# A change to a kernel

A Trainium2 kernel in raw Bass. Each change is traced through the code before it is run; then its result is given, and at the end why.

## The inputs

From the reference program:

~~~python
kernel_name = 'mk_decoder_postln_d2_seqx_r8_98fb0b'
~~~

The reference program's inputs, by name, type and shape:

~~~text
x: float32 [8, 128, 512]
ctx_4096: float32 [8, 128, 512]
mask_1x1xSxS2_ff0: float32 [1, 1, 128, 128]
L0_attn_w_down: float32 [128, 512]
L0_attn_b_down: float32 [128]
L0_attn_w_up: float32 [512, 128]
L0_attn_b_up: float32 [512]
L0_attn_gate1: float32 []
L0_attn_hy_in_w: float32 [552, 128]
L0_attn_hy_conv_w: float32 [288, 1, 7]
L0_attn_hy_conv_b: float32 [288]
L0_attn_hy_dt_bias: float32 [4]
L0_attn_hy_A_log: float32 [4]
L0_attn_hy_D: float32 [4]
L0_attn_hy_fcD_w: float32 [4, 256]
L0_attn_hy_norm_w: float32 [256]
L0_attn_hy_out_w: float32 [128, 256]
L0_xattn_Wq: float32 [1536, 512]
L0_xattn_Wk: float32 [384, 512]
L0_xattn_Wv: float32 [384, 512]
L0_xattn_Wo: float32 [512, 1536]
L0_ffn_gate_w: int32 [512, 1792]
L0_ffn_gate_z: int32 [4, 1792]
L0_ffn_gate_s: float32 [4, 1792]
L0_ffn_up_w: int32 [512, 1792]
L0_ffn_up_z: int32 [4, 1792]
L0_ffn_up_s: float32 [4, 1792]
L0_ffn_down_w: int32 [1792, 512]
L0_ffn_down_z: int32 [14, 512]
L0_ffn_down_s: float32 [14, 512]
L1_attn_w_qkv: float32 [1536, 512]
L1_attn_b_qkv: float32 [1536]
L1_attn_w_out: float32 [512, 512]
L1_attn_b_out: float32 [512]
L1_xattn_Wq: float32 [4096, 512]
L1_xattn_Wk: float32 [1024, 512]
L1_xattn_Wv: float32 [1024, 512]
L1_xattn_Wo: float32 [512, 4096]
L1_xattn_q_norm_w: float32 [128]
L1_xattn_k_norm_w: float32 [128]
L1_ffn_W: float32 [512, 512]
L1_ffn_b: float32 [512]
L1_ffn_A: float32 [8, 16, 512]
L1_ffn_B: float32 [8, 512, 16]
L1_ffn_router_W: float32 [8, 512]
L1_ffn_router_b: float32 [8]
~~~

## The kernel

This version passes the check below. Parts that the changes do not touch are left out, as marked.

~~~python
import math
from contextlib import ExitStack
import numpy as np
import concourse.bass as bass
from concourse import mybir
from concourse.alu_op_type import AluOpType as ALU
FP32 = mybir.dt.float32
F32R = mybir.dt.float32r
INT32 = mybir.dt.int32
ACT = mybir.ActivationFunctionType
AX = mybir.AxisListType.X
P = 128
B, S, D = 8, 128, 512
KC = D // P
TOK = B * S
HALF = 512
# ... lines 17 to 19 left out
def raw(ap):
    return ap.bitcast(FP32)
class Memory:
    def __init__(self, sb):
        self.xtok = sb("xtok", [P, B, D])
        self.xT_hi = sb("xT_hi", [P, KC, TOK], F32R)
        self.xT_lo = sb("xT_lo", [P, KC, TOK], F32R)
        self.cT_hi = sb("cT_hi", [P, KC, TOK], F32R)
        self.cT_lo = sb("cT_lo", [P, KC, TOK], F32R)
        self.ident, self.ones = sb("ident", [P, P]), sb("ones", [P, P])
# ... lines 30 to 32 left out
        self.norm_bank = None
class Chain:
# ... lines 35 to 40 left out
    def end(self):
        assert self.n == self.per, (self.n, self.per)
def three(pe, out, a_hi, a_lo, b_hi, b_lo, first, last):
    pe.matmul(out, a_hi, b_hi, start=first, stop=False)
    pe.matmul(out, a_lo, b_hi, start=False, stop=False)
    return pe.matmul(out, a_hi, b_lo, start=False, stop=last)
# ... lines 47 to 49 left out
def norm_vector(dve, m, s, transposed=True):
    for b in range(B):
        dve.bn_stats(m.stats[:, b, :], m.xtok[:, b, :]).then_inc(s["stats"], 1)
    dve.wait_ge(s["stats"], B)
    for b in range(B):
        dve.bn_aggr(m.meanvar[:, b, :], m.stats[:, b, :]).then_inc(s["aggr"], 1)
    dve.wait_ge(s["aggr"], B)
    dve.tensor_scalar(m.var[:, :], m.meanvar[:, :, 1], LN_EPS, None, ALU.add).then_inc(s["var"], 1)
    dve.wait_ge(s["rstd"], 1)
    for b in range(B + 2):
        if b < B:
            dve.tensor_scalar(m.xtok[:, b, :], m.xtok[:, b, :], m.meanvar[:, b, 0:1], m.rstd[:, b:b + 1],
                              ALU.subtract, ALU.mult).then_inc(s["x"], 1)
        if transposed and b >= 2:
            t = b - 2
            dve.wait_ge(s["hi"], t + 1)
            dve.tensor_tensor(m.xT_lo[:, :, t * P:(t + 1) * P], m.norm_bank[t % 2][:, :].rearrange("p (c n) -> p c n", c=KC),
                              raw(m.xT_hi[:, :, t * P:(t + 1) * P]), ALU.subtract).then_inc(s["lo"], 1)
def norm_gpsimd(pool, m, s):
    pool.wait_ge(s["var"], 1)
    pool.tensor_tensor(m.rstd[:, :], m.var[:, :], m.minus_half[:, 0:B], ALU.pow).then_inc(s["rstd"], 1)
def norm_tensor(pe, m, s):
    for b in range(B):
        pe.wait_ge(s["x"], b + 1)
        if b >= 2:
            pe.wait_ge(s["lo"], b - 1)
        for c in range(KC):
            last = pe.transpose(m.norm_bank[b % 2][:, c * P:(c + 1) * P], m.xtok[:, b, c * P:(c + 1) * P], m.ident[:, :])
        last.then_inc(s["turned"], 1)
def norm_scalar(act, m, s):
    for b in range(B):
        act.wait_ge(s["turned"], b + 1)
        act.activation(m.xT_hi[:, :, b * P:(b + 1) * P], m.norm_bank[b % 2][:, :].rearrange("p (c n) -> p c n", c=KC),
                       ACT.Copy).then_inc(s["hi"], 1)
# ... lines 84 to 91 left out
def hydra_stage(nc, m, io, sem):
    with ExitStack() as ctx:
        def sb(name, shape, dt=FP32):
            return ctx.enter_context(nc.sbuf_tensor("hy_" + name, shape, dt))
        def pb(name, n=HALF):
            return ctx.enter_context(nc.psum_tensor("hy_" + name, [P, n], FP32))
# ... lines 98 to 113 left out
        gate = sb("gate", [P, 1])
# ... lines 115 to 122 left out
        sp = [sb(f"sp{i}", [P, L * 2 * NH]) for i in range(6)]
# ... lines 124 to 137 left out
        bank = [pb(f"bank{i}") for i in range(6)]
# ... lines 139 to 145 left out
        with nc.Block() as block:
            @block.sync
            def _(sp_):
# ... lines 149 to 167 left out
            def _(pool):
# ... lines 169 to 197 left out
            def _(pe):
# ... lines 199 to 264 left out
            def _(act):
# ... lines 266 to 275 left out
                with act.Fori(0, LAYERS) as i:
# ... lines 277 to 295 left out
                    for t in range(L):
                        act.wait_ge(s["y_tr"], L * i + t + 1)
                        for c in range(2):
                            act.activation(yT[:, c, t * P:(t + 1) * P], bank[2 + t % 2][:, c * P:(c + 1) * P], ACT.Copy,
                                           scale=norm_w[:, c:c + 1]).then_inc(s["y_T"], 1)
# ... lines 301 to 304 left out
            def _(dve):
# ... lines 306 to 309 left out
                pre = Chain(dve, s["alpha"])
# ... lines 311 to 317 left out
                with dve.Fori(0, LAYERS) as i:
# ... lines 319 to 371 left out
                    for t in range(L + 1):
# ... lines 373 to 379 left out
                        if t:
                            dve.wait_ge(s["y_mm"], L * i + t)
                            dve.tensor_tensor(yz[:, t - 1, :], bank[(t - 1) % 2][:, 0:DIN], z_act[:, t - 1, :], ALU.mult).then_inc(s["yz"], 1)
# ... lines 383 to 387 left out
                dve.wait_ge(ld["up"], 48)
                dve.scalar_tensor_tensor(m.xtok[:, :, :], m.xtok[:, :, :], 2.0, bc(b_up[:, :], 1, [P, B, D]), ALU.mult, ALU.add).then_inc(s["xres"], 1)
                for h in range(2):
                    cols = slice(h * HALF, (h + 1) * HALF)
                    dve.wait_ge(s["u"], 2 * LAYERS + h + 1)
                    pre.step(dve.tensor_scalar(x_mid[:, cols], x_mid[:, cols], mix[:, 0:1], None, ALU.mult))
                    dve.scalar_tensor_tensor(hm[:, cols], uT[:, cols], mix[:, 1:2], x_mid[:, cols], ALU.mult, ALU.add).then_inc(s["mixed"], 1)
                dve.wait_ge(s["xres"], 1)
                for b in range(B):
                    dve.wait_ge(s["up_mm"], b + 1)
                    dve.tensor_tensor(m.xtok[:, b, :], m.xtok[:, b, :], bank[b % 2][:, :], ALU.add).then_inc(s["resid"], 1)
def cross0_stage(nc, m, io, sem):
    G, HD, Q = 4, 96, 4
    ROW, BLOCKS = 32, 3
    FEATS = G * HD
    KEYS = 2 * P
    UNITS = Q * B
    CTX_ITEMS = B + 2 * BLOCKS
    FILLS = UNITS
    PIECES_Q, PIECES_O = KC, BLOCKS
    STEPS = UNITS + 4
    with ExitStack() as ctx:
        def sb(name, shape, dt=FP32):
            return ctx.enter_context(nc.sbuf_tensor("xa0_" + name, shape, dt))
        def pb(name, n=HALF):
            return ctx.enter_context(nc.psum_tensor("xa0_" + name, [P, n], FP32))
        SLOT = KC * FEATS
        raw_k, raw_v = (m.pre[:, n * SLOT:(n + 1) * SLOT].rearrange("p (c n) -> p c n", c=KC) for n in range(2))
        raw_q = raw_k
        raw_o = m.pre[:, SLOT:2 * SLOT].rearrange("p (j n) -> p j n", j=BLOCKS)
        wide_hi, wide_lo = (sb(n, [P, 2, SLOT], F32R) for n in ("wide_hi", "wide_lo"))
        k_hi, k_lo, v_hi, v_lo = (w[:, n, :].rearrange("p (c n) -> p c n", c=KC) for n in range(2) for w in (wide_hi, wide_lo))
        q0_hi, q0_lo = (sb(n, [P, SLOT], F32R) for n in ("q_hi", "q_lo"))
        spare_hi, spare_lo = (x[:, 0:3, :].rearrange("p c n -> p (c n)") for x in (m.cT_hi, m.cT_lo))
        out_hi, out_lo = (x[:, 2 * TOK:2 * TOK + 2 * BLOCKS * P].rearrange("p (a n) -> p a n", a=2) for x in (spare_hi, spare_lo))
        kT = sb("kT", [P, BLOCKS, B, KEYS])
        v = sb("v", [P, B, 2, FEATS])
        qT = sb("qT", [P, 2, BLOCKS, 2 * P])
        prob = sb("prob", [P, 3, Q, KEYS])
        prT = sb("prT", [P, 2 * Q, P])
        peak, total, inv = (sb(n, [P, 3, Q]) for n in ("peak", "total", "inv"))
        score = pb("score", 4 * HALF)
        score4 = score[:, :].rearrange("p (r n) -> p r n", r=4)
        turn = pb("turn", 2 * HALF)
# ... lines 432 to 438 stand in the diff
        def wq(i):
            hi, lo = (q0_hi, q0_lo) if i % 2 == 0 else (spare_hi, spare_lo)
            return [w[:, 0:SLOT].rearrange("p (c n) -> p c n", c=KC) for w in (hi, lo)]
        def wo(i):
            return [w[:, 1 - i % 2, :].rearrange("p (j n) -> p j n", j=BLOCKS) for w in (wide_hi, wide_lo)]
        def mixed(w, c):
            return w[:, c, :].rearrange("p (g j f) -> p j g f", g=G, j=BLOCKS)
        def blocks(w, c):
            return w[:, c, :].rearrange("p (j g f) -> p j g f", g=G, j=BLOCKS)
# ... lines 448 to 451 left out
        with nc.Block() as block_:
            @block_.sync
            def _(sp):
                src = io["wq0"].rearrange("(c p) (g i n) -> p c g i n", p=P, g=G, i=Q)
                out = io["wo0"].rearrange("(g i j f) n -> f g i j n", g=G, i=Q, j=BLOCKS)
                for i in range(Q):
                    if i == 0:
                        sp.wait_ge(s["k_lo"], KC)
                    else:
                        sp.wait_ge(s["split_q"], PIECES_Q * i)
                    for g in range(G):
                        sp.dma_start(raw_q[:, :, g * HD:(g + 1) * HD], src[:, :, g, i, :]).then_inc(s["ld_q"], 16)
                    if i == 0:
                        sp.wait_ge(s["v_lo"], 1)
                    else:
# ... lines 467 to 472 stand in the diff
                    one = m.ones[:, 0:1].unsqueeze(2).unsqueeze(2).to_broadcast(list(src.shape)) if len(src.shape) == 4 else \
                        bc(m.ones[:, 0:1], 2, [P, 1, src.shape[2]])
                    pool.tensor_tensor(hi, src, one, ALU.mult).then_inc(s["hi"], 1)
                    pool.wait_ge(s["hi"], n)
                    pool.tensor_tensor(lo, src, raw(hi), ALU.subtract).then_inc(done, 1)
                def split_q(i, c):
                    if c == 0:
                        pool.wait_ge(s["ld_q"], 16 * G * (i + 1))
                        if i == 1:
                            pool.wait_ge(s["pre_mm"], CTX_ITEMS)
                        if i >= 2:
                            pool.wait_ge(s["q_mm"], B * (i - 1))
                    hi, lo = wq(i)
                    split(mixed(raw_q, c), blocks(hi, c), blocks(lo, c), s["split_q"], (PIECES_Q + PIECES_O) * i + c + 1)
                def split_o(i, j):
                    if j == 0:
                        pool.wait_ge(s["ld_o"], 16 * G * (i + 1))
                        if i < 2:
                            pool.wait_ge(s["pre_mm"], CTX_ITEMS + (B if i == 0 else B + 2 * BLOCKS))
                        else:
                            pool.wait_ge(s["rows"], B * (i - 1))
                    hi, lo = wo(i)
                    split(raw_o[:, j:j + 1, :], hi[:, j:j + 1, :], lo[:, j:j + 1, :], s["split_o"],
                          (PIECES_Q + PIECES_O) * i + PIECES_Q + j + 1)
                norm_gpsimd(pool, m, n0)
                for c in range(PIECES_Q):
                    split_q(0, c)
                for j in range(PIECES_O):
                    split_o(0, j)
                for t in range(STEPS):
                    u = t - 3
                    if UNITS - B <= u < UNITS:
                        batch_rstd(pool, m, n1, u % B)
                    if t < UNITS:
                        pool.wait_ge(s["inv"], t + 1)
                        pool.tensor_tensor(prob[:, t % 3, :, :], prob[:, t % 3, :, :], bc(inv[:, t % 3, :], 2, [P, Q, KEYS]),
# ... lines 509 to 516 left out
            def _(pe):
                def keys(out, x_hi, x_lo, j, h):
                    cols = slice(h * HALF, (h + 1) * HALF)
# ... lines 520 to 522 left out
                def values_of(out, x_hi, x_lo, b):
                    cols = slice(b * P, (b + 1) * P)
# ... lines 525 to 527 left out
                def queries(f, out):
                    p = f // 2
                    i, cols = p // 4, slice(p % 4 * 2 * P, (p % 4 + 1) * 2 * P)
                    if f % (2 * 4) == 0:
                        pe.wait_ge(s["split_q"], PIECES_Q * (i + 1))
                    hi, lo = wq(i)
# ... lines 534 to 565 left out
                def scores(u):
# ... lines 567 to 573 left out
                    for j in range(BLOCKS):
                        for r in range(G):
                            part = slice(r * ROW, (r + 1) * ROW)
# ... lines 577 to 602 left out
                def out_rows(u):
                    i = u // B
                    pe.wait_ge(s["out_lo"], u + 1)
                    pe.wait_ge(s["q"], min(u + 6, FILLS))
                    if u % B == 0:
                        pe.wait_ge(s["split_o"], PIECES_O * (i + 1))
                    if u:
                        pe.wait_ge(s["add"], u)
                    hi, lo = wo(i)
                    for j in range(BLOCKS):
                        cols = slice(j * P, (j + 1) * P)
                        last = three(pe, rows[:, :], out_hi[:, u % 2, cols], out_lo[:, u % 2, cols], hi[:, j, :], lo[:, j, :],
                                     j == 0, j == BLOCKS - 1)
                    last.then_inc(s["rows"], 1)
# ... lines 617 to 641 left out
            def _(act):
# ... lines 643 to 707 left out
            def _(dve):
                dve.wait_ge(s["v_hi"], 1)
                dve.tensor_tensor(v_lo, raw_v, raw(v_hi), ALU.subtract).then_inc(s["v_lo"], 1)
                for c in range(KC):
                    dve.wait_ge(s["k_hi"], c + 1)
                    dve.tensor_tensor(blocks(k_lo, c), mixed(raw_k, c), raw(blocks(k_hi, c)), ALU.subtract).then_inc(s["k_lo"], 1)
# ... lines 714 to 730 left out
                        dve.tensor_tensor(m.xtok[:, b, :], m.xtok[:, b, :], rows[:, :], ALU.add).then_inc(s["add"], 1)
# ... lines 732 to 748 left out
def cross1_stage(nc, m, io, sem):
    G, HD, Q = 8, 128, 4
    UNITS = G * B
    QW, KW = Q * HD, 2 * HD
    PIECES_Q, PIECES_KV, PIECES_O = 4, 2, 4
    STEPS = UNITS + 4
    with ExitStack() as ctx:
        def sb(name, shape, dt=FP32):
            return ctx.enter_context(nc.sbuf_tensor("xa1_" + name, shape, dt))
        def pb(name):
            return ctx.enter_context(nc.psum_tensor("xa1_" + name, [P, HALF], FP32))
# ... lines 760 to 767 left out
        v_hi, v_lo = (sb(n, [P, 3, HD], F32R) for n in ("v_hi", "v_lo"))
        prob = sb("prob", [P, 2, Q, S])
        pr_hi, pr_lo = (sb(n, [P, Q, S], F32R) for n in ("pr_hi", "pr_lo"))
        peak, total, inv = (sb(n, [P, 2, Q]) for n in ("peak", "total", "inv"))
        out_hi, out_lo = (sb(n, [P, 2, Q, S], F32R) for n in ("out_hi", "out_lo"))
        qp, kvp, qt, kt, score, turn, mixed, rows = (pb(n) for n in ("qp", "kvp", "qt", "kt", "score", "turn", "mixed", "rows"))
# ... lines 774 to 778 left out
        with nc.Block() as block:
            @block.sync
            def _(sp):
# ... lines 782 to 803 left out
            def _(pool):
                def split(src, hi, lo, done, n):
                    one = bc(m.ones[:, 0:1], 2, [P, src.shape[1], src.shape[2]])
                    pool.tensor_tensor(hi, src, one, ALU.mult).then_inc(s["hi"], 1)
# ... lines 808 to 816 left out
                def split_q(g, i):
# ... lines 818 to 823 left out
                def split_o(g, i):
# ... lines 825 to 856 left out
            def _(pe):
                def project_kv(u):
                    g, b = u // B, u % B
                    cols = slice(b * P, (b + 1) * P)
# ... lines 861 to 871 left out
                def project_q(u):
                    g, b = u // B, u % B
                    cols = slice(b * P, (b + 1) * P)
# ... lines 875 to 916 left out
                def out_rows(u):
                    g = u // B
                    pe.wait_ge(s["out_lo"], u + 1)
                    if u % B == 0:
                        pe.wait_ge(s["split_o"], PIECES_O * (g + 1))
                    if u:
                        pe.wait_ge(s["add"], u)
                    for h in range(Q):
                        last = three(pe, rows[:, :], out_hi[:, u % 2, h, :], out_lo[:, u % 2, h, :],
                                     o_hi[:, g % 2, h, :], o_lo[:, g % 2, h, :], h == 0, h == Q - 1)
                    last.then_inc(s["rows"], 1)
# ... lines 928 to 963 left out
            def _(act):
# ... lines 965 to 1015 left out
            def _(dve):
# ... lines 1017 to 1026 left out
                for t in range(STEPS):
                    u = t - 2
                    if 0 <= u < UNITS:
# ... lines 1030 to 1032 left out
                        dve.reciprocal(inv[:, u % 2, :], total[:, u % 2, :]).then_inc(s["inv"], 1)
                    u = t - 4
                    if 0 <= u:
# ... lines 1036 to 1039 left out
                        dve.tensor_tensor(m.xtok[:, b, :], m.xtok[:, b, :], rows[:, :], ALU.add).then_inc(s["add"], 1)
# ... lines 1041 to 1044 left out
                    if t < UNITS:
# ... lines 1046 to 1048 left out
                        dve.tensor_tensor(v_lo[:, t % 3, :], kvp[:, HD:KW], raw(v_hi[:, t % 3, :]), ALU.subtract).then_inc(s["v_lo"], 1)
                    u = t - 2
                    if 0 <= u < UNITS:
# ... lines 1052 to 1054 left out
                        dve.tensor_tensor(pr_lo[:, :, :].rearrange("p h n -> p (h n)"), turn[:, :],
                                          raw(pr_hi[:, :, :]).rearrange("p h n -> p (h n)"), ALU.subtract).then_inc(s["pr_lo"], 1)
                    if t < UNITS:
# ... lines 1058 to 1060 left out
                        dve.tensor_reduce(ssq[:, 0:Q], qn[:, :, :], AX, ALU.add).then_inc(s["ssq"], 1)
# ... lines 1062 to 1067 left out
                    if 0 <= u < UNITS:
                        dve.wait_ge(s["score"], u + 1)
                        if u >= 2:
                            dve.wait_ge(s["turn"], u - 1)
                        dve.tensor_tensor(prob[:, u % 2, :, :], score[:, :].rearrange("p (h n) -> p h n", h=Q),
                                          bc(mask[:, :], 1, [P, Q, S]), ALU.add).then_inc(s["masked"], 1)
# ... lines 1074 to 1078 left out
                    if u >= UNITS - B:
                        batch_low(dve, m, n4, u % B, kt[:, :])
                    if t < UNITS:
# ... lines 1082 to 1085 left out
                        dve.tensor_tensor(qn[:, :, :], qp[:, :].rearrange("p (h n) -> p h n", h=Q), bc(rs[:, 0:Q], 2, [P, Q, HD]),
                                          ALU.mult).then_inc(s["qn"], 1)
                        dve.tensor_scalar(kn[:, :], kvp[:, 0:HD], rs[:, Q:Q + 1], None, ALU.mult).then_inc(s["kn"], 1)
                    u = t - 2
                    if 0 <= u < UNITS:
                        dve.wait_ge(s["out_hi"], u + 1)
                        if u >= 2:
                            dve.wait_ge(s["rows"], u - 1)
                        dve.tensor_tensor(out_lo[:, u % 2, :, :].rearrange("p h n -> p (h n)"), mixed[:, :],
                                          raw(out_hi[:, u % 2, :, :]).rearrange("p h n -> p (h n)"), ALU.subtract).then_inc(s["out_lo"], 1)
INNER = 1792
# ... lines 1097 to 1256 stand in the diff
AC = AH // HC
def batch_stats(dve, m, s, b):
    dve.bn_stats(m.stats[:, b, :], m.xtok[:, b, :]).then_inc(s["stats"], 1)
    dve.wait_ge(s["stats"], b + 1)
    dve.bn_aggr(m.meanvar[:, b, :], m.stats[:, b, :]).then_inc(s["aggr"], 1)
    dve.wait_ge(s["aggr"], b + 1)
    dve.tensor_scalar(m.var[:, b:b + 1], m.meanvar[:, b, 1:2], LN_EPS, None, ALU.add).then_inc(s["var"], 1)
def batch_rstd(pool, m, s, b):
    pool.wait_ge(s["var"], b + 1)
    pool.tensor_tensor(m.rstd[:, b:b + 1], m.var[:, b:b + 1], m.minus_half[:, 0:1], ALU.pow).then_inc(s["rstd"], 1)
def batch_scale(dve, m, s, b):
    dve.wait_ge(s["rstd"], b + 1)
    dve.tensor_scalar(m.xtok[:, b, :], m.xtok[:, b, :], m.meanvar[:, b, 0:1], m.rstd[:, b:b + 1],
                      ALU.subtract, ALU.mult).then_inc(s["x"], 1)
def batch_turn(pe, m, s, b, bank):
    pe.wait_ge(s["x"], b + 1)
    for c in range(KC):
        last = pe.transpose(bank[:, c * P:(c + 1) * P], m.xtok[:, b, c * P:(c + 1) * P], m.ident[:, :])
    last.then_inc(s["turned"], 1)
def batch_high(act, m, s, b, bank):
    act.wait_ge(s["turned"], b + 1)
    act.activation(m.xT_hi[:, :, b * P:(b + 1) * P], bank.rearrange("p (c n) -> p c n", c=KC), ACT.Copy).then_inc(s["hi"], 1)
def batch_low(dve, m, s, b, bank):
    dve.wait_ge(s["hi"], b + 1)
    dve.tensor_tensor(m.xT_lo[:, :, b * P:(b + 1) * P], bank.rearrange("p (c n) -> p c n", c=KC),
                      raw(m.xT_hi[:, :, b * P:(b + 1) * P]), ALU.subtract).then_inc(s["lo"], 1)
def self_stage(nc, m, io, sem):
    UNITS = B * AC
    PAIR = 2 * P
    ROW = 32
# ... lines 1287 to 1289 left out
    with ExitStack() as ctx:
        def sb(name, shape, dt=FP32):
            return ctx.enter_context(nc.sbuf_tensor("sa_" + name, shape, dt))
        def pb(name, n=HALF):
            return ctx.enter_context(nc.psum_tensor("sa_" + name, [P, n], FP32))
# ... lines 1295 to 1313 left out
        peak, total, inv = (sb(n, [P, 3, HC]) for n in ("peak", "total", "inv"))
        score = pb("score", 4 * HALF)
        score4 = score[:, :].rearrange("p (j n) -> p j n", j=4)
        turn = pb("turn", HC * S)
# ... lines 1318 to 1323 left out
        def pair_qk(pe, p, c, q_out, k_out):
            cols = slice(p * PAIR, (p + 1) * PAIR)
# ... lines 1326 to 1348 left out
        with nc.Block() as block:
            @block.sync
            def _(sp):
                cols = io["w_qkvT"].rearrange("(c p) n -> p c n", p=P)
# ... lines 1353 to 1364 left out
            def _(pool):
# ... lines 1366 to 1369 left out
                pool.tensor_tensor(w_lo[:, :, D:2 * D], raw_k, raw(w_hi[:, :, D:2 * D]), ALU.subtract).then_inc(s["k_lo"], 1)
# ... lines 1371 to 1387 left out
            def _(pe):
# ... lines 1389 to 1422 left out
                def out_rows(b):
                    pe.wait_ge(s["oT_lo"], AC * (b + 1))
                    pe.wait_ge(s["o_lo"], 1)
                    for c in range(AC):
                        last = three(pe, proj[:, :], oT_hi[:, b % 2, c, :], oT_lo[:, b % 2, c, :], wo_hi[:, c, :], wo_lo[:, c, :],
                                     c == 0, c == AC - 1)
                    last.then_inc(s["rows"], 1)
# ... lines 1430 to 1474 left out
            def _(act):
# ... lines 1476 to 1541 left out
            def _(dve):
# ... lines 1543 to 1551 left out
                dve.tensor_copy(wv_hi[:, :, :], raw_v).then_inc(s["v_hi"], 1)
                dve.wait_ge(s["v_hi"], 1)
                dve.tensor_tensor(wv_lo[:, :, :], raw_v, raw(wv_hi[:, :, :]), ALU.subtract).then_inc(s["v_lo"], 1)
# ... lines 1555 to 1563 left out
                        dve.tensor_tensor(m.xtok[:, b, :], m.xtok[:, b, :], proj[:, :], ALU.add).then_inc(s["add"], 1)
# ... lines 1565 to 1597 left out
def lora_stage(nc, m, io, sem):
    with ExitStack() as ctx:
        def sb(name, shape, dt=FP32):
            return ctx.enter_context(nc.sbuf_tensor("lo_" + name, shape, dt))
        def pb(name):
            return ctx.enter_context(nc.psum_tensor("lo_" + name, [P, HALF], FP32))
# ... lines 1604 to 1615 left out
        low = [pb(f"low{i}") for i in range(2)]
        rows = [pb(f"rows{i}") for i in range(2)]
# ... lines 1618 to 1622 left out
        with nc.Block() as block:
            @block.sync
            def _(sp):
# ... lines 1626 to 1636 left out
            def _(pool):
                pool.wait_ge(s["ld_w"], 48)
                pool.wait_ge(s["hi"], 2)
                pool.tensor_tensor(w_lo[:, :, :], w_raw[:, :, :], raw(w_hi[:, :, :]), ALU.subtract).then_inc(s["lo"], 1)
                pool.tensor_tensor(b_lo[:, :], b_raw[:, :], raw(b_hi[:, :]), ALU.subtract).then_inc(s["lo"], 1)
                norm_gpsimd(pool, m, n5)
            @block.tensor
            def _(pe):
# ... lines 1645 to 1649 left out
                pe.wait_ge(s["lo"], 1)
                for n in range(2):
# ... lines 1652 to 1654 left out
                    last.then_inc(s["low"], 1)
                pe.wait_ge(s["wide"], 1)
                pe.matmul(small[:, 64:64 + B], wide[:, :, :].rearrange("b e r -> b (e r)"), m.ident[0:B, 0:B], start=True, stop=True).then_inc(s["route"], 1)
                pe.wait_ge(s["lo"], 2)
                for b in range(B):
# ... lines 1660 to 1665 left out
                    three(pe, rows[b % 2][:, :], t_hi[:, b, :], t_lo[:, b, :], b_hi[:, :], b_lo[:, :], False, True).then_inc(s["rows"], 1)
            @block.scalar
            def _(act):
# ... lines 1669 to 1671 left out
            def _(dve):
                ch = Chain(dve, s["chain"])
                for src, dst in ((m.xT_hi, q_hi), (m.xT_lo, q_lo)):
                    ch.step(dve.tensor_reduce(dst[:, :, :].rearrange("p c b -> p (c b)"),
                                              raw(src[:, :, :]).rearrange("p c (b s) -> p (c b) s", s=S)[:, :, Q_FIRST:Q_END], AX, ALU.add))
# ... lines 1677 to 1679 left out
                dve.tensor_copy(w_hi[:, :, :], w_raw[:, :, :]).then_inc(s["hi"], 1)
                dve.tensor_copy(b_hi[:, :], b_raw[:, :]).then_inc(s["hi"], 1)
# ... lines 1682 to 1691 left out
                dve.wait_ge(s["low"], 2)
                for n in range(2):
                    bs = slice(4 * n, 4 * n + 4)
                    ch.step(dve.tensor_tensor(t[:, bs, :], low[n][:, :].rearrange("p (b s) -> p b s", b=4), bc(route[:, bs], 2, [P, 4, S]), ALU.mult))
                dve.tensor_copy(t_hi[:, :, :], t[:, :, :]).then_inc(s["t_hi"], 1)
                dve.wait_ge(s["t_hi"], 1)
                dve.tensor_tensor(t_lo[:, :, :], t[:, :, :], raw(t_hi[:, :, :]), ALU.subtract).then_inc(s["t_lo"], 1)
                dve.tensor_tensor(m.xtok[:, :, :], m.xtok[:, :, :], bc(bias[:, :], 1, [P, B, D]), ALU.add).then_inc(s["res"], 1)
                dve.wait_ge(s["res"], 1)
                for b in range(B):
                    dve.wait_ge(s["rows"], b + 1)
                    dve.tensor_tensor(m.xtok[:, b, :], m.xtok[:, b, :], rows[b % 2][:, :], ALU.add).then_inc(s["add"], 1)
# ... lines 1704 to 1710 stand in the diff
            return ctx.enter_context(nc.sbuf_tensor(name, shape, dt))
# ... lines 1712 to 1717 stand in the diff
                early.close()
            def sem(name):
                used.append(nc.alloc_semaphore(name))
                return used[-1]
            stage(nc, m, io, sem)
            if n < len(STAGES) - 1:
                nc.clear_and_free_semaphores(used)
                nc.all_engine_barrier()
def own_features():
# ... lines 1727 to 1732 left out
def kernel(**inputs):
# ... lines 1734 to 1738 left out
    host = {
        "x": a["x"], "xT": T(a["x"].reshape(TOK, D)),
# ... lines 1741 to 1745 left out
        "ctxT": T(a["ctx_4096"].reshape(TOK, D)), "mask": a["mask_1x1xSxS2_ff0"],
        **{w.lower() + n: T(a[f"L{n}_xattn_{w}"]) for n in "01" for w in ("Wq", "Wk", "Wv", "Wo")},
        **{f"{w}_{x}": a[f"L0_ffn_{w}_{x}"] for w in ("gate", "up", "down") for x in "wzs"},
        "w_qkvT": T(a["L1_attn_w_qkv"]), "b_qkv": a["L1_attn_b_qkv"], "w_oT": T(a["L1_attn_w_out"]), "b_out": a["L1_attn_b_out"],
        "own": own_features(), "alibi": alibi_bias(),
        "f_wT": T(a["L1_ffn_W"]), "f_b": a["L1_ffn_b"], "f_aT": T(a["L1_ffn_A"].reshape(E_ * R_, D)),
        "f_bT": np.ascontiguousarray(a["L1_ffn_B"].transpose(0, 2, 1)).reshape(E_ * R_, D),
# ... lines 1753 to 1756 left out
    arrays, io = {}, {}
# ... lines 1758 to 1760 left out
        io[name] = tensor
    io["out"] = nc.dram_tensor("out", (B, S, D), FP32, kind="ExternalOutput").ap()
# ... lines 1763 to 1765 left out
~~~

## The check

Each version is built for the chip and then run in the instruction-level simulator with its race detector on. The run must end, and the outputs must be finite and agree with the reference within bounds. A version can fail by a data race, a semaphore race, a deadlock, NaN or inf, wrong values, a read of memory that it has not written, or a refusal by the build. The simulator fills memory that was never written with NaN and refuses most reads of bytes that still belong to an earlier tile.

## Change 1, to the kernel above

~~~diff
--- before.py
+++ after.py
@@ -432,7 +432,7 @@
         pv, rows = pb("pv"), pb("rows")
         m.norm_bank = [pv, rows]
         s = {n: sem("xa0_" + n) for n in (
-            "k_hi", "k_lo", "v_hi", "v_lo", "ld_q", "ld_o", "hi", "split_q", "split_o", "pre_mm", "pre_ev", "q_mm", "q",
+            "k_hi", "k_lo", "v_hi", "v_lo", "ld_q", "ld_o", "ld_next", "hi", "split_q", "split_o", "pre_mm", "pre_ev", "q_mm", "q",
             "score", "peak", "exp", "inv", "norm", "turn", "prT", "pv", "out_hi", "out_lo", "rows", "add")}
         n0 = norm_sems(sem, "n0")
         n1 = norm_sems(sem, "n1")
@@ -467,6 +467,11 @@
                         sp.wait_ge(s["split_o"], PIECES_O * i)
                     for g in range(G):
                         sp.dma_start(raw_o[g * ROW:(g + 1) * ROW, :, :], out[:, g, i, :, :]).then_inc(s["ld_o"], 16)
+                ffn_scales(sp, io, m.scales, s["ld_next"])
+                sp.wait_ge(s["split_q"], PIECES_Q * Q)
+                sp.wait_ge(s["split_o"], PIECES_O * Q)
+                ffn_stage_inputs(sp, io, *ffn_stage_buffer(m.pre), 0, s["ld_next"])
+                sp.wait_ge(s["ld_next"], 96)
             @block_.gpsimd
             def _(pool):
                 def split(src, hi, lo, done, n):
@@ -1097,160 +1102,249 @@
 MT = 2
 TURNS = INNER // (MT * P)
 WIDE = MT * P
+TILES = INNER // P
+def ffn_stage_inputs(sp, io, dest_q, dest_z, g, done):
+    cols = slice(g * WIDE, (g + 1) * WIDE)
+    for n, w in enumerate(("gate", "up")):
+        sp.dma_start(dest_q[:, :, n, :], io[w + "_w"].rearrange("(c p) n -> p c n", p=P)[:, :, cols]).then_inc(done, 16)
+        sp.dma_start(dest_z[:, :, n, :], io[w + "_z"][:, cols].partition_broadcast(P)).then_inc(done, 16)
+def ffn_stage_buffer(flat):
+    return [flat[:, n * KC * 2 * WIDE:(n + 1) * KC * 2 * WIDE].bitcast(INT32).rearrange("p (c a n) -> p c a n", c=KC, a=2) for n in range(2)]
+def ffn_scales(sp, io, dest, done):
+    for n, w in enumerate(("gate", "up")):
+        sp.dma_start(dest[n * KC * TILES:(n + 1) * KC * TILES, :], io[w + "_s"].rearrange("g (t n) -> (g t) n", n=P)).then_inc(done, 16)
 def ffn0_stage(nc, m, io, sem):
+    UNITS = 4 * TURNS
+    RING = 6
+    LAST = TURNS - 1
     with ExitStack() as ctx:
         def sb(name, shape, dt=FP32):
             return ctx.enter_context(nc.sbuf_tensor("ff_" + name, shape, dt))
         def pb(name):
             return ctx.enter_context(nc.psum_tensor("ff_" + name, [P, HALF], FP32))
-        gu_q, gu_z = (sb(n, [P, KC, 2, WIDE], INT32) for n in ("gu_q", "gu_z"))
-        gu_s, gu_w = (sb(n, [P, KC, 2, WIDE]) for n in ("gu_s", "gu_w"))
-        gu_hi, gu_lo = (sb(n, [P, KC, 2, WIDE], F32R) for n in ("gu_hi", "gu_lo"))
+        other = sb("other", [P, 2 * KC * 2 * WIDE])
+        stage = [ffn_stage_buffer(m.pre), ffn_stage_buffer(other)]
+        w = sb("w", [P, 2, KC, 2, WIDE], F32R)
+        sT = sb("sT", [P, 2, KC, TILES])
+        acc = sb("acc", [P, 2, 4, HALF])
         dn_q, dn_z = (sb(n, [P, MT, D], INT32) for n in ("dn_q", "dn_z"))
         dn_s, dn_w = (sb(n, [P, MT, D]) for n in ("dn_s", "dn_w"))
-        dn_hi, dn_lo = (sb(n, [P, MT, D], F32R) for n in ("dn_hi", "dn_lo"))
-        act_g = sb("act_g", [P, 2, HALF])
-        h = sb("h", [P, 2, HALF])
-        h_hi, h_lo = (sb(n, [P, MT, TOK], F32R) for n in ("h_hi", "h_lo"))
-        gate = [pb(f"gate{i}") for i in range(2)]
-        up = [pb(f"up{i}") for i in range(2)]
+        dn_hi, dn_lo = (sb(n, [P, 2, MT, D], F32R) for n in ("dn_hi", "dn_lo"))
+        h_hi, h_lo = (x[:, :, :].rearrange("p (a k) n -> p a k n", a=2) for x in (m.cT_hi, m.cT_lo))
+        ring = [pb(f"ring{i}") for i in range(RING)]
         rows = [pb(f"rows{i}") for i in range(2)]
-        m.norm_bank = gate
         s = {n: sem("ff_" + n) for n in (
-            "ld_gu", "ld_dn", "sub_gu", "sub_dn", "w_gu", "w_dn", "hi_gu", "hi_dn", "lo_gu", "lo_dn", "gate",
-            "up", "silu", "h", "h_hi", "h_lo", "rows", "add")}
+            "ld_gu", "ld_dn", "w_first", "w", "sT_mm", "sT", "grp", "ca", "cd", "sum", "silu", "h", "h_hi", "h_lo",
+            "dn_sub", "dn_w", "dn_hi", "dn_lo", "rows", "add")}
         n2 = norm_sems(sem, "n2")
-        CHAINS = 2 * MT
+        mid, end, drain = {}, {}, []
+        for n in range(4, 4 * LAST):
+            g, j = n // 4, n % 4
+            mid[n], end[n] = [(g - 1, 2 * j)], [(g - 1, 2 * j + 1)]
+        n = 4 * LAST
+        for j in range(2):
+            mid[n + j] = [(LAST - 1, 4 * j), (LAST - 1, 4 * j + 1)]
+            end[n + j] = [(LAST - 1, 4 * j + 2), (LAST - 1, 4 * j + 3)]
+        end[n + 2], mid[n + 3], end[n + 3] = [(LAST, 0)], [(LAST, 1)], [(LAST, 2)]
+        drain = [(LAST, b) for b in range(3, B)]
+        def column(n, i):
+            t = MT * (n // 4) + n % MT
+            return sT[:, i // 4, i % 4, t:t + 1]
         with nc.Block() as block:
             @block.sync
             def _(sp):
-                def load(g):
-                    sp.wait_ge(s["sub_gu"], g)
-                    sp.wait_ge(s["w_gu"], g)
-                    cols = bass.ds(g * WIDE, WIDE)
-                    for n, w in enumerate(("gate", "up")):
-                        q, z, sc = (io[f"{w}_{x}"] for x in "wzs")
-                        sp.dma_start(gu_q[:, :, n, :], q.rearrange("(c p) n -> p c n", p=P)[:, :, cols]).then_inc(s["ld_gu"], 16)
-                        sp.dma_start(gu_z[:, :, n, :], z[:, cols].partition_broadcast(P)).then_inc(s["ld_gu"], 16)
-                        sp.dma_start(gu_s[:, :, n, :], sc[:, cols].partition_broadcast(P)).then_inc(s["ld_gu"], 16)
-                    sp.wait_ge(s["sub_dn"], g)
-                    sp.wait_ge(s["w_dn"], g)
-                    rows_ = bass.ds(g * MT, MT)
-                    sp.dma_start(dn_q[:, :, :], io["down_w"].rearrange("(m p) n -> p m n", p=P)[:, rows_, :]).then_inc(s["ld_dn"], 16)
-                    sp.dma_start(dn_z[:, :, :], io["down_z"][rows_, :].partition_broadcast(P)).then_inc(s["ld_dn"], 16)
-                    sp.dma_start(dn_s[:, :, :], io["down_s"][rows_, :].partition_broadcast(P)).then_inc(s["ld_dn"], 16)
-                load(0)
-                with sp.Fori(1, TURNS) as g:
-                    load(g)
+                for g in range(TURNS):
+                    if g:
+                        if g >= 3:
+                            sp.wait_ge(s["w"], KC * (g - 2))
+                        elif g == 2:
+                            sp.wait_ge(s["w_first"], KC)
+                        ffn_stage_inputs(sp, io, *stage[g % 2], g, s["ld_gu"])
+                        sp.wait_ge(s["dn_sub"], g)
+                        sp.wait_ge(s["dn_w"], MT * g)
+                    part = slice(g * MT, (g + 1) * MT)
+                    sp.dma_start(dn_q[:, :, :], io["down_w"].rearrange("(m p) n -> p m n", p=P)[:, part, :]).then_inc(s["ld_dn"], 16)
+                    sp.dma_start(dn_z[:, :, :], io["down_z"][part, :].partition_broadcast(P)).then_inc(s["ld_dn"], 16)
+                    sp.dma_start(dn_s[:, :, :], io["down_s"][part, :].partition_broadcast(P)).then_inc(s["ld_dn"], 16)
             @block.gpsimd
             def _(pool):
-                def scale(g):
-                    pool.wait_ge(s["sub_gu"], g + 1)
-                    pool.tensor_tensor(gu_w[:, :, :, :], gu_w[:, :, :, :], gu_s[:, :, :, :], ALU.mult).then_inc(s["w_gu"], 1)
-                    pool.wait_ge(s["sub_dn"], g + 1)
-                    pool.tensor_tensor(dn_w[:, :, :], dn_w[:, :, :], dn_s[:, :, :], ALU.mult).then_inc(s["w_dn"], 1)
-                def low(g):
-                    pool.wait_ge(s["hi_gu"], g + 1)
-                    pool.tensor_tensor(gu_lo[:, :, :, :], gu_w[:, :, :, :], raw(gu_hi[:, :, :, :]), ALU.subtract).then_inc(s["lo_gu"], 1)
-                    pool.wait_ge(s["hi_dn"], g + 1)
-                    pool.tensor_tensor(dn_lo[:, :, :], dn_w[:, :, :], raw(dn_hi[:, :, :]), ALU.subtract).then_inc(s["lo_dn"], 1)
-                scale(0)
-                low(0)
-                with pool.Fori(1, TURNS) as g:
-                    scale(g)
-                    low(g)
-                norm_gpsimd(pool, m, n2)
+                def low(n):
+                    g, half, k = n // 4, n % 4 // 2, n % MT
+                    cols = slice(half * HALF, (half + 1) * HALF)
+                    pool.wait_ge(s["h_hi"], n + 1)
+                    pool.tensor_tensor(h_lo[:, g % 2, k, cols], acc[:, n % 2, 2, :], raw(h_hi[:, g % 2, k, cols]),
+                                       ALU.subtract).then_inc(s["h_lo"], 1)
+                def total(n, a):
+                    pool.wait_ge(s["cd"], 4 * n + 2 + 2 * a)
+                    pool.tensor_tensor(acc[:, n % 2, 2 * a, :], acc[:, n % 2, 2 * a, :], acc[:, n % 2, 2 * a + 1, :], ALU.add).then_inc(s["sum"], 1)
+                for c in (1, 3):
+                    q, z = stage[0]
+                    pool.tensor_tensor(w[:, 0, c, :, :], q[:, c, :, :], z[:, c, :, :], ALU.subtract).then_inc(s["w_first"], 1)
+                for n in range(UNITS):
+                    g, j = n // 4, n % 4
+                    if n:
+                        low(n - 1)
+                    total(n, 0)
+                    if g < LAST:
+                        q, z = stage[(g + 1) % 2]
+                        if j == 0:
+                            pool.wait_ge(s["ld_gu"], 64 * (g + 1))
+                            pool.wait_ge(s["grp"], 32 * g)
+                        pool.tensor_tensor(w[:, (g + 1) % 2, j, :, :], q[:, j, :, :], z[:, j, :, :], ALU.subtract).then_inc(s["w"], 1)
+                    if j == 0:
+                        pool.wait_ge(s["dn_sub"], g + 1)
+                        for k in range(MT):
+                            pool.tensor_tensor(dn_w[:, k, :], dn_w[:, k, :], dn_s[:, k, :], ALU.mult).then_inc(s["dn_w"], 1)
+                    total(n, 1)
+                low(UNITS - 1)
+                for b in range(B):
+                    batch_rstd(pool, m, n2, b)
             @block.tensor
             def _(pe):
-                def group(g):
-                    pe.wait_ge(s["lo_gu"], g + 1)
-                    for j in range(CHAINS):
-                        half, k = j // MT, j % MT
-                        cols = slice(half * HALF, (half + 1) * HALF)
-                        pe.wait_ge(s["h"], CHAINS * g + max(j - 1, 0))
-                        for n, (bank, done) in enumerate(((gate[j % 2], s["gate"]), (up[j % 2], s["up"]))):
-                            for c in range(KC):
-                                last = three(pe, bank[:, :], gu_hi[:, c, n, k * P:(k + 1) * P], gu_lo[:, c, n, k * P:(k + 1) * P],
-                                             m.xT_hi[:, c, cols], m.xT_lo[:, c, cols], c == 0, c == KC - 1)
-                            last.then_inc(done, 1)
-                    pe.wait_ge(s["lo_dn"], g + 1)
-                    for b in range(B):
-                        pe.wait_ge(s["h_lo"], CHAINS * g + MT * (b // 4 + 1))
-                        pe.wait_ge(s["add"], B * g + max(b - 1, 0))
-                        for k in range(MT):
-                            last = three(pe, rows[b % 2][:, :], h_hi[:, k, b * P:(b + 1) * P], h_lo[:, k, b * P:(b + 1) * P],
-                                         dn_hi[:, k, :], dn_lo[:, k, :], k == 0, k == MT - 1)
-                        last.then_inc(s["rows"], 1)
-                group(0)
-                with pe.Fori(1, TURNS) as g:
-                    group(g)
-                norm_tensor(pe, m, n2)
+                def group(n, i):
+                    q = 8 * n + i
+                    g, half, k, c, a = n // 4, n % 4 // 2, n % MT, i % 4, i // 4
+                    cols = slice(half * HALF, (half + 1) * HALF)
+                    if q >= RING:
+                        pe.wait_ge(s["cd"] if i % 2 else s["ca"], (q - RING) // 2 + 1)
+                    elif q == RING - 1:
+                        pe.wait_ge(s["sT"], 1)
+                    f = slice(k * P, (k + 1) * P)
+                    bank = ring[q % RING]
+                    pe.matmul(bank[:, :], w[:, g % 2, c, a, f], m.xT_hi[:, c, cols], start=True, stop=False)
+                    pe.matmul(bank[:, :], w[:, g % 2, c, a, f], m.xT_lo[:, c, cols], start=False, stop=True).then_inc(s["grp"], 1)
+                def out_rows(g, b):
+                    r = B * g + b
+                    half = b // 4
+                    pe.wait_ge(s["dn_lo"], MT * (g + 1))
+                    pe.wait_ge(s["h_lo"], 4 * g + 2 * (half + 1))
+                    if r >= 2:
+                        pe.wait_ge(s["add"], r - 1)
+                    for k in range(MT):
+                        last = three(pe, rows[r % 2][:, :], h_hi[:, g % 2, k, b * P:(b + 1) * P], h_lo[:, g % 2, k, b * P:(b + 1) * P],
+                                     dn_hi[:, g % 2, k, :], dn_lo[:, g % 2, k, :], k == 0, k == MT - 1)
+                    last.then_inc(s["rows"], 1)
+                def turn(b):
+                    if b == 0:
+                        pe.wait_ge(s["cd"], 4 * UNITS)
+                        pe.wait_ge(s["ca"], 4 * UNITS)
+                    if b >= 2:
+                        pe.wait_ge(n2["lo"], b - 1)
+                    batch_turn(pe, m, n2, b, ring[b % 2][:, :])
+                pe.transpose(ring[RING - 1][:, 0:2 * KC * TILES], m.scales[0:2 * KC * TILES, :],
+                             m.ident[0:2 * KC * TILES, 0:2 * KC * TILES]).then_inc(s["sT_mm"], 1)
+                for n in range(UNITS):
+                    g, j = n // 4, n % 4
+                    if n == 0:
+                        pe.wait_ge(s["w_first"], KC)
+                    elif j == 0:
+                        pe.wait_ge(s["w"], KC * g)
+                    for i in range(4):
+                        group(n, i)
+                    for r in mid.get(n, ()):
+                        out_rows(*r)
+                    for i in range(4, 8):
+                        group(n, i)
+                    for r in end.get(n, ()):
+                        out_rows(*r)
+                for n, r in enumerate(drain):
+                    out_rows(*r)
+                    if n:
+                        turn(n - 1)
+                for b in range(len(drain) - 1, B):
+                    turn(b)
             @block.scalar
             def _(act):
-                def group(g):
-                    for j in range(CHAINS + 1):
-                        if j < CHAINS:
-                            act.wait_ge(s["gate"], CHAINS * g + j + 1)
-                            act.activation(act_g[:, j % 2, :], gate[j % 2][:, :], ACT.Silu).then_inc(s["silu"], 1)
-                        if j:
-                            n = j - 1
-                            half, k = n // MT, n % MT
-                            act.wait_ge(s["h"], CHAINS * g + n + 1)
-                            act.wait_ge(s["rows"], B * g)
-                            act.activation(h_hi[:, k, half * HALF:(half + 1) * HALF], h[:, n % 2, :], ACT.Copy).then_inc(s["h_hi"], 1)
-                group(0)
-                with act.Fori(1, TURNS) as g:
-                    group(g)
-                norm_scalar(act, m, n2)
+                def part(n, i):
+                    act.wait_ge(s["grp"], 8 * n + i + 1)
+                    act.activation(acc[:, n % 2, i // 2, :], ring[(8 * n + i) % RING][:, :], ACT.Copy, scale=column(n, i)).then_inc(s["ca"], 1)
+                def high(n):
+                    g, half, k = n // 4, n % 4 // 2, n % MT
+                    act.wait_ge(s["h"], n + 1)
+                    if g >= 2:
+                        act.wait_ge(s["rows"], B * (g - 1))
+                    act.activation(h_hi[:, g % 2, k, half * HALF:(half + 1) * HALF], acc[:, n % 2, 2, :], ACT.Copy).then_inc(s["h_hi"], 1)
+                act.wait_ge(s["sT_mm"], 1)
+                act.activation(sT[:, :, :, :].rearrange("p a c t -> p (a c t)"), ring[RING - 1][:, 0:2 * KC * TILES], ACT.Copy).then_inc(s["sT"], 1)
+                act.wait_ge(s["sT"], 1)
+                for n in range(UNITS):
+                    g, j = n // 4, n % 4
+                    if n >= 2:
+                        act.wait_ge(s["h_lo"], n - 1)
+                    part(n, 0)
+                    part(n, 2)
+                    if n:
+                        high(n - 1)
+                    if j == 1:
+                        for k in range(MT):
+                            act.wait_ge(s["dn_w"], MT * g + k + 1)
+                            if g >= 2 and k == 0:
+                                act.wait_ge(s["rows"], B * (g - 1))
+                            act.activation(dn_hi[:, g % 2, k, :], dn_w[:, k, :], ACT.Copy).then_inc(s["dn_hi"], 1)
+                    act.wait_ge(s["sum"], 2 * n + 1)
+                    act.activation(acc[:, n % 2, 0, :], acc[:, n % 2, 0, :], ACT.Silu).then_inc(s["silu"], 1)
+                    part(n, 4)
+                    part(n, 6)
+                high(UNITS - 1)
+                for b in range(B):
+                    batch_high(act, m, n2, b, ring[b % 2][:, :])
             @block.vector
             def _(dve):
-                def subtract(g):
-                    dve.wait_ge(s["ld_gu"], 96 * (g + 1))
-                    dve.wait_ge(s["lo_gu"], g)
-                    dve.tensor_tensor(gu_w[:, :, :, :], gu_q[:, :, :, :], gu_z[:, :, :, :], ALU.subtract).then_inc(s["sub_gu"], 1)
-                    dve.wait_ge(s["ld_dn"], 48 * (g + 1))
-                    dve.wait_ge(s["lo_dn"], g)
-                    dve.tensor_tensor(dn_w[:, :, :], dn_q[:, :, :], dn_z[:, :, :], ALU.subtract).then_inc(s["sub_dn"], 1)
-                def high_gu(g):
-                    dve.wait_ge(s["w_gu"], g + 1)
-                    dve.wait_ge(s["up"], CHAINS * g)
-                    dve.tensor_copy(gu_hi[:, :, :, :], gu_w[:, :, :, :]).then_inc(s["hi_gu"], 1)
-                def high_dn(g):
-                    dve.wait_ge(s["w_dn"], g + 1)
-                    dve.wait_ge(s["rows"], B * g)
-                    dve.tensor_copy(dn_hi[:, :, :], dn_w[:, :, :]).then_inc(s["hi_dn"], 1)
-                def group(g, last):
-                    for j in range(CHAINS + 1):
-                        if j < CHAINS:
-                            dve.wait_ge(s["silu"], CHAINS * g + j + 1)
-                            dve.wait_ge(s["up"], CHAINS * g + j + 1)
-                            dve.wait_ge(s["h_lo"], CHAINS * g + max(j - 1, 0))
-                            dve.tensor_tensor(h[:, j % 2, :], act_g[:, j % 2, :], up[j % 2][:, :], ALU.mult).then_inc(s["h"], 1)
-                        if j:
-                            n = j - 1
-                            half, k = n // MT, n % MT
-                            dve.wait_ge(s["h_hi"], CHAINS * g + n + 1)
-                            dve.tensor_tensor(h_lo[:, k, half * HALF:(half + 1) * HALF], h[:, n % 2, :],
-                                              raw(h_hi[:, k, half * HALF:(half + 1) * HALF]), ALU.subtract).then_inc(s["h_lo"], 1)
-                        if j == 1 and not last:
-                            subtract(g + 1)
-                    if not last:
-                        high_gu(g + 1)
-                    for b in range(B):
-                        dve.wait_ge(s["rows"], B * g + b + 1)
-                        dve.wait_ge(s["add"], B * g + b)
-                        dve.tensor_tensor(m.xtok[:, b, :], m.xtok[:, b, :], rows[b % 2][:, :], ALU.add).then_inc(s["add"], 1)
-                    if not last:
-                        high_dn(g + 1)
-                subtract(0)
-                high_gu(0)
-                high_dn(0)
-                group(0, False)
-                with dve.Fori(1, TURNS - 1) as g:
-                    group(g, False)
-                group(TURNS - 1, True)
-                dve.wait_ge(s["add"], B * TURNS)
-                norm_vector(dve, m, n2)
+                def part(n, i):
+                    dve.wait_ge(s["grp"], 8 * n + i + 1)
+                    dve.wait_ge(s["ca"], 4 * n + i // 2 + 1)
+                    dve.scalar_tensor_tensor(acc[:, n % 2, i // 2, :], ring[(8 * n + i) % RING][:, :], column(n, i), acc[:, n % 2, i // 2, :],
+                                             ALU.mult, ALU.add).then_inc(s["cd"], 1)
+                def product(n):
+                    dve.wait_ge(s["silu"], n + 1)
+                    dve.wait_ge(s["sum"], 2 * n + 2)
+                    dve.tensor_tensor(acc[:, n % 2, 2, :], acc[:, n % 2, 0, :], acc[:, n % 2, 2, :], ALU.mult).then_inc(s["h"], 1)
+                def add_rows(g, b):
+                    r = B * g + b
+                    dve.wait_ge(s["rows"], r + 1)
+                    if g:
+                        dve.wait_ge(s["add"], r - B + 1)
+                    dve.tensor_tensor(m.xtok[:, b, :], m.xtok[:, b, :], rows[r % 2][:, :], ALU.add).then_inc(s["add"], 1)
+                q, z = stage[0]
+                for c in (0, 2):
+                    dve.tensor_tensor(w[:, 0, c, :, :], q[:, c, :, :], z[:, c, :, :], ALU.subtract).then_inc(s["w_first"], 1)
+                dve.wait_ge(s["sT"], 1)
+                for n in range(UNITS):
+                    g, j = n // 4, n % 4
+                    for r in end.get(n - 1, ()):
+                        add_rows(*r)
+                    if n:
+                        product(n - 1)
+                    if j == 0:
+                        dve.wait_ge(s["ld_dn"], 48 * (g + 1))
+                        if g:
+                            dve.wait_ge(s["dn_lo"], MT * g)
+                        dve.tensor_tensor(dn_w[:, :, :], dn_q[:, :, :], dn_z[:, :, :], ALU.subtract).then_inc(s["dn_sub"], 1)
+                    part(n, 1)
+                    part(n, 3)
+                    for r in mid.get(n, ()):
+                        add_rows(*r)
+                    part(n, 5)
+                    part(n, 7)
+                    if j == 1:
+                        for k in range(MT):
+                            dve.wait_ge(s["dn_hi"], MT * g + k + 1)
+                            dve.tensor_tensor(dn_lo[:, g % 2, k, :], dn_w[:, k, :], raw(dn_hi[:, g % 2, k, :]), ALU.subtract).then_inc(s["dn_lo"], 1)
+                for r in end[UNITS - 1]:
+                    add_rows(*r)
+                product(UNITS - 1)
+                for b in range(B):
+                    if b >= 3:
+                        add_rows(LAST, b)
+                    if b >= 5:
+                        batch_low(dve, m, n2, b - 5, ring[(b - 5) % 2][:, :])
+                    dve.wait_ge(s["add"], B * LAST + b + 1)
+                    batch_stats(dve, m, n2, b)
+                    if b:
+                        batch_scale(dve, m, n2, b - 1)
+                batch_scale(dve, m, n2, B - 1)
+                for b in range(3, B):
+                    batch_low(dve, m, n2, b, ring[b % 2][:, :])
 AH = 32
 AD = D // AH
 HC = P // AD
@@ -1704,7 +1798,7 @@
                 dve.wait_ge(s["add"], B)
                 norm_vector(dve, m, n5, transposed=False)
 STAGES = (hydra_stage, cross0_stage, ffn0_stage, self_stage, cross1_stage, lora_stage)
-PREFETCHED = 2
+PREFETCHED = 3
 def program(nc, io):
     with ExitStack() as ctx:
         def sb(name, shape, dt=FP32):
@@ -1712,6 +1806,7 @@
         m = Memory(sb)
         early = ctx.enter_context(ExitStack())
         m.pre = early.enter_context(nc.sbuf_tensor("pre", [P, KC * TOK], FP32))
+        m.scales = early.enter_context(nc.sbuf_tensor("scales", [P, P], FP32))
         for n, stage in enumerate(STAGES):
             used = []
             if n == PREFETCHED:
~~~

### Trace

1. The hunks in order.
   - cross0 semaphores: adds "ld_next".
   - cross0 sync queue: loads the ffn scales into m.scales and turn 0's gate/up weights and zeros into m.pre, then waits for ld_next at 96.
   - ffn0: Fori loops become 28 unrolled units. New buffers are `other`, `w`, `sT`, `acc` and double dn_hi/dn_lo. h_hi/h_lo alias m.cT_hi/m.cT_lo. PSUM is `ring` (6) plus `rows` (2). A batch norm tail replaces norm_vector.
   - PREFETCHED becomes 3, and program allocates m.scales [P, P].

2. Constants: INNER=1792, so TURNS=7, WIDE=256, TILES=14, UNITS=28, LAST=6. `ffn_stage_buffer` takes 2 x 2048 words, exactly the 4096 of m.pre and of `other`. The scales fill rows 0..55 and 56..111 of 128.

3. Does the prefetch overwrite live bytes of m.pre? raw_q holds words 0..1535 and raw_o 1536..3071. `sp.wait_ge(s["split_q"], PIECES_Q * Q)` is 16 and split_o is 12, all pieces. Each increment is on the lo op, which waits for the hi op, so both readers of src are finished. raw_k and raw_v were covered by the earlier k_lo and v_lo waits. ld_next receives 2 x 16 + 4 x 16 = 96, the full total. The stage's barrier then orders ffn0's readers, and m.pre and m.scales now live until stage 3.

4. Space. ffn0 holds pre and scales 16.5 KiB, other 16, w 16, acc 16, dn_q/z/s/w 16, dn_hi/lo 16 and sT 0.44, about 97 KiB. The printed Memory buffers add about 81 KiB. That is well below the usable size of roughly 208 KiB. PSUM is 6 + 2 = 8 banks, exactly full.

5. The cT alias. cross0 already overwrites parts of cT through spare_hi and out_hi, so no later stage can count on the old context there. Later refills lie in lines left out.

6. Arithmetic. The transpose of scales [112,128] gives [128,112], ordered a, c, t, and `column` picks a=i//4, c=i%4, t=2g+k. `group` uses the same c, a and k. q-z are integers stored in F32R, so a hi/lo pair of x suffices if they are small; the value range is not printed. int32 inputs with a float output run on GpSimd in SBUF only. ACT.Copy with a [P,1] scale is legal, and scalar_tensor_tensor takes one PSUM tensor.

7. Can ld_gu at 64 be met by the next load? Load 2 waits w_first >= 4, which does not cover load 1's arrival. However, sp in iteration 1 first waits dn_w >= 2, and Pool issues dn_w at n=0 after its own `ld_gu` wait. Load 2 therefore starts after that wait passed. In general load g needs dn_w >= 2(g-1), behind Pool's wait for 64(g-1). The question closes there.
   Reuse of stage[g%2] waits w >= 4(g-2), the completion of turn g-2's subtraction; for g=2, w_first=4 covers both engines' readers.

8. Ring reuse: q=8n+i. q=5 waits sT, since the scale transpose sits in ring[5]. q=6 needs ca >= 1 (q=0); q=7 needs cd >= 1 (q=1). For n=27, i=7: q=223, cd >= 109, which is odd evacuation index 108, q=217. ACT takes even and DVE odd parts in increasing order, so counts match slots.

9. acc reuse. act part(n,0) waits h_lo >= n-1, meaning low(n-2) is finished. That follows product, both totals and silu of n-2. DVE's part waits ca >= 4n+i//2+1 for the partial under it. total(n,0) needs cd 4n+2, total(n,1) 4n+4; silu needs sum 2n+1, product 2n+2. Each value equals the producer's count.

10. w reuse: Pool at group g writes w[(g+1)%2] after grp >= 32g, which ends turn g-1's matmuls. PE waits w >= 4g at turn g. At g=6 no further w is made, and w=24 satisfies the last wait.

11. Down weights. DVE rewrites dn_w after dn_lo >= 2g; dn_q reload waits dn_sub and dn_w. dn_hi[g%2] and h_hi[g%2] wait rows >= 8(g-1), i.e. through turn g-2. dn_lo and h_lo follow the corresponding hi signals.

12. Is there a cycle in rows/add? For n=4..23 one row precedes group 4 and one follows group 7; DVE adds the first between part 3 and part 5, the second at the next unit's start. At n=24 PE issues r=40 and 41: add >= 39 and >= 40, where r=39 is added at that unit's start. r=42, 43 need adds 40, 41, made mid-unit. At n=26 row 48 needs h_lo >= 26, low(25), reached in unit 26 after product(25) and high(25). Row 50 needs add >= 49, made at the start of n=27. No cycle.

13. Tail. PE order is rows 51, 52, turn 0, row 53, turn 1, row 54, turn 2, row 55, turn 3, then turns 4..7. Row 52 needs low(27); product(27) precedes the DVE tail. Turn 2 needs lo >= 1, made at DVE b=5 after row 53. Turn 3 needs lo >= 2, at b=6 after row 54. Row 55 needs add >= 54, at b=5. DVE then finishes lows 3..7, with turn b needing lo >= b-1. This closes too. Turn 0 waits cd and ca at 112, so ring[0], ring[1] and xT are free.

14. Same-engine reads: act waits sT before using it; DVE waits its add >= r-B+1 before updating xtok again; batch_stats waits add >= 48+b+1. All are closed by these lines.

15. Weighing: no fault was found. The riskiest access is load 2 sharing ld_gu with load 1, closed by `sp.wait_ge(s["dn_w"], MT * g)` behind Pool's ld_gu wait. Remaining doubt is in the left-out lines and builder dtype rules. The forecast is a pass.

Verdict before the run: it passes the check (chance of passing: 87 in 100).

### Result

The version was refused by the build.

~~~text
AssertionError: tensor_tensor on nc.gpsimd: subtract with in0 dt.int32, in1 dt.int32 and out dt.float32r has no Pool-engine datapath: with a floating-point out the Pool engine runs only pow, or add, subtract and mult on floating-point inputs (neuron-cc: NCC_IBIR766 "the Pool engine only supports pow/add/subtract/mult for float TensorTensor", or NCC_IXCG966 / NCC_IXCG083 when in0 is a 32- or 64-bit integer); use nc.vector.tensor_tensor
  line 1858, in kernel: program(nc, io)
  line 1817, in program: stage(nc, m, io, sem)
  line 1169, in ffn0_stage: @block.gpsimd
  line 1182, in _: pool.tensor_tensor(w[:, 0, c, :, :], q[:, c, :, :], z[:, c, :, :], ALU.subtract).then_inc(s["w_first"], 1)
~~~

## Trying a fix

The build refuses a Pool subtract with two dt.int32 inputs and a dt.float32r output: with a floating output, Pool subtracts only floating inputs. The message points at line 1182, the `w_first` loop over chunks 1 and 3. The change views the stage buffers as INT32, declares `w` F32R and puts this subtraction on Pool; the `s["w"]` subtraction in the unit loop is the same slip. Step 6 wrongly held it legal. Both must run on the Vector engine, which the message names and which did this int32 subtraction before the change. The repair must keep four increments per turn. It must also place the `ld_gu` wait before `dn_sub`: load g+1 follows `dn_w`, hence `dn_sub`, so no later load may race that wait.

~~~diff
--- before.py
+++ after.py
@@ -1178,7 +1178,4 @@
                     pool.wait_ge(s["cd"], 4 * n + 2 + 2 * a)
                     pool.tensor_tensor(acc[:, n % 2, 2 * a, :], acc[:, n % 2, 2 * a, :], acc[:, n % 2, 2 * a + 1, :], ALU.add).then_inc(s["sum"], 1)
-                for c in (1, 3):
-                    q, z = stage[0]
-                    pool.tensor_tensor(w[:, 0, c, :, :], q[:, c, :, :], z[:, c, :, :], ALU.subtract).then_inc(s["w_first"], 1)
                 for n in range(UNITS):
                     g, j = n // 4, n % 4
@@ -1186,10 +1183,4 @@
                         low(n - 1)
                     total(n, 0)
-                    if g < LAST:
-                        q, z = stage[(g + 1) % 2]
-                        if j == 0:
-                            pool.wait_ge(s["ld_gu"], 64 * (g + 1))
-                            pool.wait_ge(s["grp"], 32 * g)
-                        pool.tensor_tensor(w[:, (g + 1) % 2, j, :, :], q[:, j, :, :], z[:, j, :, :], ALU.subtract).then_inc(s["w"], 1)
                     if j == 0:
                         pool.wait_ge(s["dn_sub"], g + 1)
@@ -1307,5 +1298,5 @@
                     dve.tensor_tensor(m.xtok[:, b, :], m.xtok[:, b, :], rows[r % 2][:, :], ALU.add).then_inc(s["add"], 1)
                 q, z = stage[0]
-                for c in (0, 2):
+                for c in range(KC):
                     dve.tensor_tensor(w[:, 0, c, :, :], q[:, c, :, :], z[:, c, :, :], ALU.subtract).then_inc(s["w_first"], 1)
                 dve.wait_ge(s["sT"], 1)
@@ -1316,4 +1307,10 @@
                     if n:
                         product(n - 1)
+                    if g < LAST:
+                        q, z = stage[(g + 1) % 2]
+                        if j == 0:
+                            dve.wait_ge(s["ld_gu"], 64 * (g + 1))
+                            dve.wait_ge(s["grp"], 32 * g)
+                        dve.tensor_tensor(w[:, (g + 1) % 2, j, :, :], q[:, j, :, :], z[:, j, :, :], ALU.subtract).then_inc(s["w"], 1)
                     if j == 0:
                         dve.wait_ge(s["ld_dn"], 48 * (g + 1))
~~~

Every int32 subtraction now runs on the Vector engine, with `w_first` still reaching 4 and `w` 24. The new `grp` wait for 32g already holds, since `part(n - 1, 7)` waited for that count. Load g+1 depends only on turn g-1's `dn_sub` and `dn_w` and older `w` counts, so no cycle appears. No space is added. The remaining risk is a second fault hidden behind the refusal, likely in left-out lines or in values. Chance of passing: 82 in 100.

The patched version passed the check.

The pass confirms that the build accepts all 28 gate and up subtractions on the Vector engine; nothing ran on a chip. The patch cures the fault for the check, giving up Pool's 26 shares; `dn_sub` now also waits for `ld_gu`. That order is one way to keep the increments of load g+1 behind the wait for load g; one semaphore per stage buffer, or a wait on `sp` for load g's count before load g+1, would do as well. "older `w` counts": load 2 waits for `w_first`, load 1 for nothing.

## Why change 1 failed

The rule comes from the builder's message: with a floating-point output, the Pool engine's `tensor_tensor` takes add, subtract and mult on floating-point inputs only, and otherwise runs only pow. Before the change these lines were protected by the division of work: Pool got floating-point operands, such as `gu_w` times `gu_s`.

On a chip. The build refuses this version, so no program exists and nothing reaches a chip.

The trace in hindsight. Step 6 went wrong. It wrote "int32 inputs with a float output run on GpSimd in SBUF only", a claim with no source that settles memory and ignores the engine's dtype rule. Steps 7 and 10 then treated these Pool subtractions as given and checked only their waits. Step 15 then called the `ld_gu` wait the riskiest access and found no fault, although it left the builder's dtype rules as a doubt.

The printed code gave the contrast. The `-` lines of change 1 kept integer subtraction on `dve`; its `+` lines moved most of the gate and up subtraction to Pool, while chunks 0 and 2 of turn 0 and the `dn_q` minus `dn_z` subtraction stayed on `dve`. The Trainium skill's page on the GPSIMD engine grants native integer arithmetic to an add whose inputs and output are all one 32-bit integer dtype, which is not this case.

The space sum of step 4, the ring counts of step 8 and the row counts of step 12 hold. Step 7's order for `ld_gu` rested on Pool waiting before `dn_w`. The patched version keeps that order with the wait on `dve` ahead of `dn_sub`, and it passed; the order with Pool was never run.

To carry over. When a change moves a `tensor_tensor` from the Vector engine to Pool, write down the operation and the dtypes of both inputs and the output, and hold them against the rule as the builder's message puts it: with a floating-point output, Pool runs only pow, or add, subtract and mult on floating-point inputs; a subtract of two int32 inputs is refused.
